# A change to a kernel

A Trainium2 kernel in Tile. Each change is traced through the code before it is run; then its result is given, and at the end why.

## The inputs

From the reference program:

~~~python
kernel_name = 'mk_decoder_preln_d2_seqx_r4_004f61'
~~~

The reference program's inputs, by name, type and shape:

~~~text
x: float32 [32, 100, 256]
ctx_768: float32 [32, 361, 192]
mask_BxS2_bk0: bool [32, 361]
mask_1x1xSxS2_bk0: bool [1, 1, 100, 361]
L0_attn_w_qkv: float32 [256, 768]
L0_attn_w_proj: float32 [256, 256]
L0_xattn_ln_x_g: float32 [192]
L0_xattn_ln_x_b: float32 [192]
L0_xattn_ln_l_g: float32 [256]
L0_xattn_ln_l_b: float32 [256]
L0_xattn_qn_g: float32 [64]
L0_xattn_kn_g: float32 [64]
L0_xattn_Wq: float32 [256, 256]
L0_xattn_Wkv: float32 [512, 192]
L0_xattn_Wlkv: float32 [512, 256]
L0_xattn_Wo: float32 [256, 256]
L0_xattn_bo: float32 [256]
L0_ffn_in_proj_w: float32 [768, 256]
L0_ffn_in_proj_b: float32 [768]
L0_ffn_out_proj_w: float32 [256, 256]
L0_ffn_out_proj_b: float32 [256]
L0_ffn_gate_w: float32 [8, 256]
L0_ffn_gate_b: float32 [8]
L0_ffn_expert_w: float32 [8, 256, 256]
L0_ffn_expert_b: float32 [8, 256]
L0_ffn_ln1_w: float32 [256]
L0_ffn_ln1_b: float32 [256]
L0_ffn_ln2_w: float32 [256]
L0_ffn_ln2_b: float32 [256]
L1_attn_wq: float32 [256, 256]
L1_attn_bq: float32 [256]
L1_attn_wk: float32 [256, 256]
L1_attn_bk: float32 [256]
L1_attn_wv: float32 [256, 256]
L1_attn_bv: float32 [256]
L1_attn_wo: float32 [256, 256]
L1_attn_bo: float32 [256]
L1_attn_w1: float32 [16, 256]
L1_attn_b1: float32 [256]
L1_attn_w2: float32 [256, 16]
L1_attn_b2: float32 [16]
L1_attn_hadamard: float32 [8, 8]
L1_attn_rot: float32 [16, 8, 3]
L1_xattn_ln_gamma: float32 [256]
L1_xattn_ln_beta: float32 [256]
L1_xattn_Wq: float32 [256, 1024]
L1_xattn_Wkv: float32 [192, 2048]
L1_xattn_Wo: float32 [1024, 256]
L1_xattn_bo: float32 [256]
L1_ffn_shared_w1: float32 [1024, 256]
L1_ffn_shared_w2: float32 [256, 1024]
L1_ffn_experts_w1: float32 [8, 1024, 256]
L1_ffn_experts_w2: float32 [8, 256, 1024]
L1_ffn_gate_w: float32 [8, 256]
~~~

## The kernel

This version passes the check below. Parts that the changes do not touch are left out, as marked.

~~~python
from contextlib import ExitStack
import numpy as np
import concourse.bass as bass
import concourse.tile as tile
from concourse import mybir
from concourse.masks import make_identity
from concourse._compat import with_exitstack
F32 = mybir.dt.float32
U8 = mybir.dt.uint8
U32 = mybir.dt.uint32
I32 = mybir.dt.int32
AF = mybir.ActivationFunctionType
ALU = mybir.AluOpType
AX = mybir.AxisListType
P = 128
B, T, D = 32, 100, 256
S2, DC = 361, 192
G = 4
NG = B // G
GT = G * T
H = 16
XH = 4
E = 8
HID = 1024
NTOK = B * T
NCH = NTOK // 128
TILES = (2 * NTOK + E * 127) // 128
ROW = D + E + 1
# ... lines 29 to 51 left out
def kernel_body(ctx: ExitStack, tc: tile.TileContext, io: dict, out: bass.AP):
# ... lines 53 to 87 left out
    def bc(ap, axis, n):
        ap = ap.unsqueeze(axis)
        shape = list(ap.shape)
        shape[axis] = n
        return ap.to_broadcast(shape)
# ... lines 93 to 99 left out
    def evac_affine(dst, src, scale=None, bias=None):
# ... lines 101 to 106 left out
        elif scale is None:
            nc.vector.tensor_scalar(dst, src, bias, None, ALU.add)
        elif bias is None:
# ... lines 110 to 177 left out
    xrows = [xpool.tile([T, G, ROW], F32, tag=f"x{g}", name=f"x{g}") for g in range(NG)]
# ... lines 179 to 204 left out
    for g in range(1, NG):
        load_x(g)
    def heads_attention(pool, w, wo, bias, norm, turn, res, fill):
        qTs, kTs, vas, sms, exs, eTs, backs, oTs, turned_ = {}, {}, {}, {}, {}, {}, {}, {}, {}
        def queries_or_keys(g, m):
# ... lines 210 to 218 left out
            if m < 2:
                for e, keep in enumerate((col("even"), col("odd"))):
# ... lines 221 to 225 left out
                    elif e == 0:
# ... lines 227 to 229 left out
            elif bias is None:
# ... lines 231 to 263 left out
            tok = slice(i * T, (i + 1) * T)
            both = [sc_tile() for _ in range(2)]
            for j in range(4):
                for r in range(4):
                    p0, c, e = 32 * r, j // 2, j % 2
                    nc.tensor.matmul(
                        both[r // 2][:T, r % 2, j * T : (j + 1) * T],
                        qTs[g][p0 : p0 + 32, e, c, tok], kTs[g][p0 : p0 + 32, c, tok],
                        start=True, stop=True,
                    )
            return both
        def masked(s, hf, ps):
            sm = pool.tile([T, 8, T], F32, tag="s", name="s", bufs=3)
            nc.vector.tensor_tensor(
                sm.rearrange("p (r j) k -> p r j k", r=2),
                ps[:T, :, :GT].rearrange("p r (j k) -> p r j k", k=T),
                bc(bc(causal, 1, 4), 1, 2), ALU.add,
            )
            sms[s, hf] = sm
        def lowered(s, hf):
            sm = sms[s, hf]
            nmx = small.tile([T, 8], F32, tag="nmx", name="nmx")
            nc.vector.tensor_reduce(nmx, sm, AX.X, ALU.max, negate=True)
            nc.gpsimd.tensor_tensor(sm, sm, bc(nmx, 2, T), ALU.add)
        def exponentials(s, hf):
            ex = pool.tile([T, 8, T], F32, tag="ex", name="ex", bufs=4)
            nc.scalar.activation(ex, sms.pop((s, hf)), AF.Exp, scale=0.25)
            exs[s, hf] = ex
        def turn_weights(s):
            for r in range(4):
                pt = mm_tile()
                for j in range(4):
                    nc.tensor.transpose(
                        pt[:T, j * T : (j + 1) * T], exs[s, r // 2][:, 4 * (r % 2) + j, :],
                        ident[:T, :T],
                    )
                eT = pool.tile([T, 4, T], F32, tag="eT", name="eT", bufs=5)
                nc.scalar.copy(eT.rearrange("p j q -> p (j q)"), pt[:T, :GT])
                eTs[s, r] = eT
            exs.pop((s, 0)), exs.pop((s, 1))
        def sums(s):
            po = mm_tile()
            for r in range(4):
                for j in range(4):
                    h0 = (8 * (j // 2) + 2 * r + j % 2) * 17
                    nc.tensor.matmul(
                        po[32 * j : 32 * j + 32, r * T : (r + 1) * T], vas[s][:, h0 : h0 + 32],
                        eTs[s, r][:, j, :], start=True, stop=True, tile_position=(0, 32 * j),
                    )
            back = pool.tile([P, GT], F32, tag="back", name="back")
            nc.scalar.copy(back, po[:, :GT])
            backs[s] = back
            vas.pop(s)
        def divided(s):
            pt = mm_tile()
            for r in range(4):
                nc.tensor.transpose(
                    pt[:T, r * P : (r + 1) * P], backs[s][:, r * T : (r + 1) * T], ident
                )
            p3 = pt[:T, :].rearrange("p (h d) -> p h d", d=32)
            rc = small.tile([T, H], F32, tag="rc", name="rc")
            nc.vector.reciprocal(rc, p3[:, :, 16])
            o = pool.tile([T, H, 16], F32, tag="o", name="o")
            nc.vector.tensor_tensor(o, p3[:, :, 0:16], bc(rc, 2, 16), ALU.mult)
            backs[s] = o
        def turn_sums(s):
            pt = mm_tile()
            for c in range(2):
                nc.tensor.transpose(
                    pt[:, c * T : (c + 1) * T],
                    backs[s][:, 8 * c : 8 * c + 8, :].rearrange("p h d -> p (h d)"),
                    ident[:T, :T],
                )
            oT = pool.tile([P, 2, T], F32, tag="oT", name="oT")
            nc.scalar.copy(oT.rearrange("p c t -> p (c t)"), pt[:, : 2 * T])
            oTs[s] = oT
            backs.pop(s)
        def output(s):
            oT = oTs.pop(s)
            ps = mm_tile()
# ... lines 344 to 350 stand in the diff
                queries_or_keys(0, m)
            values(0)
            ps = scores(0)
            for hf in range(2):
# ... lines 355 to 361 stand in the diff
                more = s + 1 < B
                if more:
                    ps = scores(s + 1)
                    masked(s + 1, 0, ps[0])
                if g < NG:
                    if i == 0:
                        turned_[g] = turn(g)
                    for m in ((0,), (1,), (2, 3), ())[i]:
                        queries_or_keys(g, m)
                if i >= 1 and g + 1 < NG:
                    norm(g + 1, i - 1)
                fill(s, 0)
                if 1 <= s <= B:
                    divided(s - 1)
# ... lines 376 to 381 stand in the diff
                if more:
                    lowered(s + 1, 1)
                    values(s + 1)
                if 1 <= s <= B:
                    turn_sums(s - 1)
                if more:
                    exponentials(s + 1, 0)
                if s < B:
                    sums(s)
                fill(s, 2)
                if 1 <= s <= B:
                    output(s - 1)
                if more:
                    exponentials(s + 1, 1)
                fill(s, 3)
    w1 = open_weights(1)
    x0_wa = w1.tile([P, 512], F32, name="x0_wa")
    nc.sync.dma_start(x0_wa, io["x0_wkv"][0:P])
    x0_wb = w1.tile([P, 512], F32, name="x0_wb")
    for e in range(2):
        nc.sync.dma_start(x0_wb[64 * e : 64 * e + 64], io["x0_wkv"][P:DC])
    x0_wl = weight(w1, "x0_wl", D, 768)
    x0_wo = weight(w1, "x0_wo", D, D)
    with tc.tile_pool(name="a0", bufs=2) as pool:
        xns = {}
        def norm(g, part):
            if part == 1:
                xns[g] = stats(xs[g], G, tag="n")
            elif part == 2:
                xn = pool.tile([T, G, D], F32, tag="xn", name="xn")
                centered(xn, xs[g], G, xns[g])
                xns[g] = xn
        def turn_group(g):
            xT = pool.tile([P, 2, GT], F32, tag="xT", name="xT", bufs=3)
            transposed(xT, xns.pop(g), tiles=mm_tile)
            return xT, xT
        def res(s, ps):
            xi = xs[s // G][:, s % G, :]
            nc.vector.tensor_tensor(xi, xi, ps, ALU.add)
        def fill(s, part):
            pass
        fill.steps = 0
        heads_attention(pool, a0_w, a0_wo, None, norm, turn_group, res, fill)
    close_weights(0)
    w2 = open_weights(2)
    f0_w = weight(w2, "f0_w", D, 768)
    f0_wo = weight(w2, "f0_wo", D, D)
    f0_wg = weight(w2, "f0_wg", D, P)
    f0_we = weight(w2, "f0_we", D, E * D)
    f0_eb = plain(w2, "f0_eb", [E, D])
    rope = plain(w2, "rope", [P, 3, T])
    kch = CCH + [(S2, T)]
    NK = S2 + T
    with tc.tile_pool(name="x0", bufs=2) as pool, tc.tile_pool(name="x0p", bufs=1) as fixed:
        cbuf, kbuf, mbuf = [], [], []
        for n in range(2):
            cb = fixed.tile([P, 3, DC], F32, tag=f"cb{n}", name=f"cb{n}")
            nc.gpsimd.memset(cb[96:128, 2, :], 0.0)
            cbuf.append(cb)
            mb = fixed.tile([T, NK], F32, tag=f"mb{n}", name=f"mb{n}")
            nc.gpsimd.memset(mb[:, S2:], 0.0)
            mbuf.append(mb)
        for n in range(3):
            kb = fixed.tile([P, 5, D], F32, tag=f"kb{n}", name=f"kb{n}")
            nc.gpsimd.memset(kb[96:128, 2:5, :], 0.0)
            kbuf.append(kb)
        gains = fixed.tile([P, 1], F32, name="gains")
        nc.vector.tensor_scalar(gains, col("x0_qg"), col("x0_kg"), -0.125, ALU.mult, ALU.mult)
        def latents(g, part):
            if part < 2:
                lns[g] = stats(xs[g], G, twice=True, tag="l", half=part, got=lns.get(g))
            else:
                ln = pool.tile([T, G, D], F32, tag="ln", name="ln", bufs=1)
                centered(ln, xs[g], G, lns[g])
                lns[g] = ln
        def latents_turned(ln):
            lnT = pool.tile([P, 2, GT], F32, tag="lnT", name="lnT")
            transposed(lnT, ln, "x0_lg", "x0_lb", tiles=mm_tile)
            return lnT
        cbs, cns, cTs, kbs, kns, vbs, kTs, exs, eTs, oTs = {}, {}, {}, {}, {}, {}, {}, {}, {}, {}
# ... lines 462 to 558 left out
        def keys_normed(b):
# ... lines 560 to 563 left out
            nc.gpsimd.tensor_tensor(
                kn_.rearrange("p k (h d) -> p (k h) d", d=64),
                kbs.pop(b).rearrange("p k (h d) -> p (k h) d", d=64), bc(rn, 2, 64), ALU.mult,
# ... lines 567 to 632 left out
        def divided(b, c):
# ... lines 634 to 637 left out
            nc.gpsimd.tensor_tensor(ex[:, two], ex[:, two], bc(rc, 2, NK), ALU.mult)
# ... lines 639 to 679 left out
        def at(b, f, *args):
            if 0 <= b < B:
                f(b, *args)
        with in_order():
# ... lines 684 to 688 left out
            latents(0, 1)
            latents(0, 2)
            context_normed(1, 0)
            lnTs[0] = latents_turned(lns.pop(0))
            for n in range(-4, B + 1):
                at(n + 6, context)
                at(n + 2, mask, 0)
                at(n + 2, squares)
                at(n + 1, keys_turned, 0)
                at(n, divided, 1)
                at(n + 1, keys_turned, 1)
                at(n - 1, output)
                at(n + 2, roots)
                at(n + 3, own_keys_values)
                for k in range(4):
                    at(n, turn_weights, k)
                at(n + 5, context_normed, 1)
                if 0 <= n + 4 < B:
                    context_turned(n + 4, 0)()
                g = (n + 4) // G + 1
                if (n + 4) % G == 3 and g < NG:
                    lnTs[g] = latents_turned(lns.pop(g))
                g = (n + 5) // G
                if (n + 5) % G >= 1 and g + 1 < NG:
                    latents(g + 1, (n + 5) % G - 1)
                at(n + 6, context_normed, 0)
                at(n + 2, keys_normed)
                at(n + 2, mask, 1)
                at(n + 3, keys_values, 0)
                at(n + 3, keys_values, 1)
                for c in range(2):
                    at(n + 1, scores, c)
                at(n, sums)
                out_ = context_turned(n + 4, 1) if 0 <= n + 4 < B else None
                at(n + 1, exponentials, 0)
                at(n, sums_out)
                at(n + 1, exponentials, 1)
                if out_:
                    out_()
                at(n + 1, divided, 0)
    def top2(pool, val, n, iota8, np_=T):
        top = small.tile([P, G, 8], F32, tag="top", name="top")
        idx = small.tile([P, G, 8], U32, tag="idx", name="idx")
        idf = small.tile([P, G, 2], F32, tag="idf", name="idf")
        hot = small.tile([P, 2, G, 8], F32, tag="hot", name="hot")
        for i in range(n):
            nc.vector.max(top[:np_, i, :], val[:, i, :])
            nc.vector.max_index(idx[:np_, i, :], top[:np_, i, :], val[:, i, :])
        nc.vector.tensor_copy(idf[:np_, :n, :], idx[:np_, :n, 0:2])
        for k in range(2):
            nc.vector.tensor_tensor(
                hot[:np_, k, :n, :], bc(iota8[:np_], 1, n),
                idf[:np_, :n, k : k + 1].to_broadcast([np_, n, 8]), ALU.is_equal,
            )
        return top, hot
    close_weights(1)
    w3 = open_weights(3)
    a1_w = weight(w3, "a1_w", D, 768)
    a1_wo = weight(w3, "a1_wo", D, D)
    a1_w1 = w3.tile([P, 2, D], F32, name="a1_w1")
    nc.gpsimd.memset(a1_w1, 0.0)
    for r in range(4):
        for e in range(2):
            p0 = 32 * r + 16 * e
            nc.sync.dma_start(a1_w1[p0 : p0 + 16, e, :], io["a1_w1"])
    a1_w2t = plain(w3, "a1_w2t", [16, D])
    a1_b2 = plain(w3, "a1_b2", [16, 1])
    a1_had = plain(w3, "a1_had", [16, 16])
    a1_hadT = plain(w3, "a1_hadT", [16, P])
    a1_rot = plain(w3, "a1_rot", [P, 16])
    a1_im = plain(w3, "a1_im", [P, P])
    a1_sum = plain(w3, "a1_sum", [P, 4, 32])
    a1_sel = plain(w3, "a1_sel", [P, 2, 32])
    with tc.tile_pool(name="f0", bufs=2) as pool:
        xls = {}
        xrTs, xlTs = {}, {}
        def norm(g, part):
            if part == 0:
                xls[g] = stats(xs[g], G, tag="n", shift=True)
            elif part == 1:
# ... lines 769 to 775 stand in the diff
                    ps = mm_tile()
                    for i in range(G):
                        nc.tensor.transpose(
# ... lines 779 to 796 stand in the diff
            xi = xls[s // G][:, s % G, :]
            nc.vector.tensor_tensor(xi, xi, ps, ALU.add)
        x1s, x1Ts, wts, accs = {}, {}, {}, {}
        parts = {}
        wt_dram = dram.tile([NG, E * GT], F32, name="wt_dram")
        def rows_of(g, part):
            xl = xls[g]
            if part == 0:
                nc.gpsimd.tensor_tensor(xl, xl, bc(row("f0_bo"), 1, G), ALU.add)
            elif part == 1:
                parts[g] = stats(xl, G, tag="r", shift=True)
            else:
                x1 = pool.tile([T, G, D], F32, tag="x1", name="x1")
                scaled(x1, xl, G, parts[g])
                x1s[g] = x1
                xls.pop(g)
        def gating(g, part):
            if part == 0:
                x1T = pool.tile([P, 2, GT], F32, tag="x1T", name="x1T")
                transposed(x1T, x1s.pop(g), "f0_ln1w", "f0_ln1b", tiles=mm_tile)
                pg = mm_tile()
                project(
                    pg[:, :GT], [f0_wg[:, c, :] for c in range(2)],
                    [x1T[:, c, :] for c in range(2)],
                )
                lgT = small.tile([E, GT], F32, tag="wtT", name="lgT", bufs=2)
                nc.scalar.activation(lgT, pg[:E, :GT], AF.Identity, bias=col("f0_gb", 0, E))
                x1Ts[g], parts[g] = x1T, lgT
                return
            if part == 1:
                lgT = parts[g]
                pg = mm_tile()
                for i in range(G):
                    nc.tensor.transpose(
                        pg[:T, i * E : (i + 1) * E], lgT[:, i * T : (i + 1) * T], ident[:E, :E]
                    )
                lg = small.tile([T, G, E], F32, tag="lg", name="lg")
                p3 = pg[:T, : G * E].rearrange("p (g e) -> p g e", e=E)
                nmx = small.tile([T, G], F32, tag="nmg", name="nmg")
                nc.vector.tensor_reduce(nmx, p3, AX.X, ALU.max, negate=True)
                nc.vector.tensor_tensor(lg, p3, bc(nmx, 2, E), ALU.add)
                nc.scalar.activation(lg, lg, AF.Exp)
                parts[g] = lg
                return
            lg = parts.pop(g)
            sm = small.tile([T, G], F32, tag="smg", name="smg")
            nc.vector.tensor_reduce(sm, lg, AX.X, ALU.add)
            nc.vector.reciprocal(sm, sm)
            gt = small.tile([T, G, E], F32, tag="gt", name="gt")
            nc.vector.tensor_tensor(gt, lg, bc(sm, 2, E), ALU.mult)
            _, hot = top2(pool, gt, G, row("iota", P))
            wt = small.tile([T, G, E], F32, tag="wt", name="wt")
            nc.vector.tensor_tensor(wt, hot[:T, 0], hot[:T, 1], ALU.add)
            nc.vector.tensor_tensor(wt, wt, gt, ALU.mult)
            wts[g] = [wt]
        def gates_turned(g):
            wt = wts[g][0]
            pw = mm_tile()
            for i in range(G):
                nc.tensor.matmul(
                    pw[:E, i * T : (i + 1) * T], wt[:, i, :], ident[:T, :T],
                    start=True, stop=True,
                )
            wtT = small.tile([E, GT], F32, tag="wtT", name="wtT", bufs=2)
            evac(wtT, pw[:E, :GT])
            nc.sync.dma_start(wt_dram[g].rearrange("(e t) -> e t", e=E), wtT)
            wts[g] = wtT
        wbs, xgs = {}, {}
        def gate(n):
            if n < E * NG:
                g, e = n // E, n % E
                wb = pool.tile([P, GT], F32, tag="wb", name="wb", bufs=3)
                nc.sync.dma_start(
                    wb, wt_dram[g : g + 1, e * GT : (e + 1) * GT].to_broadcast([P, GT])
                )
# ... lines 872 to 878 stand in the diff
            ps = mm_tile()
            at = slice(m * P, (m + 1) * P)
            if i == 0:
                nc.tensor.matmul(ps[:, :GT], f0_eb[:, at], wts[g], start=True, stop=False)
                if m == 0:
                    accs[g] = pool.tile([P, 2, GT], F32, tag="acc", name="acc", bufs=1)
            for e in range(2 * i, 2 * i + 2):
                for k in range(2):
                    nc.tensor.matmul(
                        ps[:, :GT], f0_we[:, k, e * D + m * P : e * D + (m + 1) * P],
                        xgs[E * g + e][:, k, :], start=(i > 0 and e == 2 * i and k == 0),
                        stop=(e == 2 * i + 1 and k == 1),
                    )
            acc = accs[g][:, m, :]
            nc.vector.tensor_tensor(
                acc, ps[:, :GT], x1Ts[g][:, m, :] if i == 0 else acc, ALU.add
            )
            if m == 1:
                xgs.pop(E * g + 2 * i), xgs.pop(E * g + 2 * i + 1)
        def end(g, part):
            if part == 0:
                yo = pool.tile([T, G, D], F32, tag="x1", name="yo")
                acc = accs.pop(g)
                x1Ts.pop(g)
                for i2 in range(2):
                    pt = mm_tile()
                    for i in range(2):
                        for c in range(2):
                            tok = slice((2 * i2 + i) * T, (2 * i2 + i + 1) * T)
                            nc.tensor.transpose(
                                pt[:T, i * D + c * P : i * D + (c + 1) * P], acc[:, c, tok], ident
                            )
                    nc.scalar.copy(
                        yo[:, 2 * i2 : 2 * i2 + 2, :].rearrange("p g d -> p (g d)"), pt[:T, :]
                    )
                x1s[g, "end"] = yo
            elif part == 1:
                parts[g, "end"] = stats(x1s[g, "end"], G, tag="e", shift=True)
            else:
                yo = x1s.pop((g, "end"))
                scaled(yo, yo, G, parts.pop((g, "end")))
                nc.gpsimd.tensor_tensor(yo, yo, bc(row("f0_ln2w"), 1, G), ALU.mult)
                nc.gpsimd.tensor_tensor(yo, yo, bc(row("f0_ln2b"), 1, G), ALU.add)
# ... lines 922 to 947 stand in the diff
        )
    close_weights(2)
    w4 = open_weights(4)
    x1_wq = weight(w4, "x1_wq", D, 1024)
    x1_wa = w4.tile([P, 2048], F32, name="x1_wa")
    nc.sync.dma_start(x1_wa, io["x1_wkv"][0:P])
    x1_wbk = w4.tile([P, 4, P], F32, name="x1_wbk")
    x1_wbv = w4.tile([P, 1024], F32, name="x1_wbv")
    for e in range(2):
        half = slice(64 * e, 64 * e + 64)
        nc.sync.dma_start(
            x1_wbk[half],
            io["x1_wkv"][P:DC, 0:1024].rearrange("p (m e n) -> e p m n", e=2, n=P)[e],
        )
        nc.sync.dma_start(x1_wbv[half], io["x1_wkv"][P:DC, 1024:2048])
    x1_wo = weight(w4, "x1_wo", 1024, D)
    share_psum(sc=3, mm=2)
    with tc.tile_pool(name="a1", bufs=2) as pool, tc.tile_pool(name="a1p", bufs=1) as fixed:
        cs = fixed.tile([P, 2, 16], F32, name="cs")
        for k, shift in enumerate((np.pi / 2, 0.0)):
            a = fixed.tile([P, 16], F32, tag=f"ang{k}", name=f"ang{k}")
            t = fixed.tile([P, 16], F32, tag=f"turns{k}", name=f"turns{k}")
            nc.vector.tensor_scalar(a, a1_rot, 0.5, float(shift), ALU.mult, ALU.add)
            nc.vector.tensor_scalar(
                t, a, float(1 / (2 * np.pi)), 12582912.0, ALU.mult, ALU.add
            )
            nc.vector.tensor_scalar(
                t, t, 12582912.0, float(-2 * np.pi), ALU.subtract, ALU.mult
            )
            nc.vector.tensor_tensor(a, a, t, ALU.add)
            nc.vector.tensor_scalar(a, a, 3.1415925, -3.1415925, ALU.min, ALU.max)
            nc.scalar.activation(cs[:, k], a, AF.Sin)
        w2h = fixed.tile([P, 2, 32], F32, name="w2h")
        nc.gpsimd.memset(w2h, 0.0)
        for c in range(2):
            ps = mm_tile()
            nc.tensor.matmul(
                ps[:, :16], a1_w2t[:, c * P : (c + 1) * P], a1_had, start=True, stop=True
            )
            evac(w2h[:, c, 0:16], ps[:, :16])
        ps = mm_tile()
        nc.tensor.matmul(ps[:, :1], a1_hadT, a1_b2, start=True, stop=True)
        b2h = fixed.tile([P, 1], F32, name="b2h")
        nc.vector.tensor_copy(b2h, ps[:, :1])
        xns, xTs, qks, vms, mos = {}, {}, {}, {}, {}
        def project_group(g, part):
            if part == 0:
                xns[g] = stats(xs[g], G, tag="n")
            elif part == 1:
                xn = pool.tile([T, G, D], F32, tag="xn", name="xn", bufs=1)
                centered(xn, xs[g], G, xns[g])
                xns[g] = xn
            elif part < 4:
                c = part - 2
                if c == 0:
                    xTs[g] = pool.tile([P, 2, GT], F32, tag="xT", name="xT")
                ps = mm_tile()
                for i in range(G):
                    nc.tensor.transpose(
                        ps[:, i * T : (i + 1) * T], xns[g][:, i, c * P : (c + 1) * P],
                        ident[:T, :T],
                    )
                nc.vector.tensor_copy(xTs[g][:, c, :], ps[:, :GT])
            elif part < 8:
                m = part - 4
                if m == 0:
                    qks[g] = pool.tile([P, 2, 2, GT], F32, tag="qk", name="qk")
                ps = mm_tile()
                project(
                    ps[:, :GT], [a1_w[:, k, m * P : (m + 1) * P] for k in range(2)],
                    [xTs[g][:, k, :] for k in range(2)],
                )
                nc.vector.tensor_scalar(
                    qks[g][:, m // 2, m % 2, :], ps[:, :GT],
                    col(("a1_bq", "a1_bk")[m // 2], m % 2), None, ALU.add,
                )
            elif part == 8:
                xm = pool.tile([P, 2, G], F32, tag="xm", name="xm")
                nc.vector.tensor_reduce(
                    xm, xTs[g].rearrange("p c (i t) -> p c i t", t=T), AX.X, ALU.add
                )
                vms[g] = xm
            elif part == 9:
# ... lines 1031 to 1045 left out
                nc.gpsimd.tensor_tensor(own, bc(vm, 3, 32), bc(a1_sel, 2, G), ALU.mult)
# ... lines 1047 to 1057 left out
        def first(g, m, i):
# ... lines 1059 to 1125 left out
        def attend(g, part):
# ... lines 1127 to 1157 left out
            if part == 2:
                nc.gpsimd.tensor_tensor(xs[g], xs[g], bc(row("a1_bo"), 1, G), ALU.add)
# ... lines 1160 to 1172 left out
        with in_order():
            for part in range(11):
                project_group(0, part)
            for n in range(16 * NG + 12):
                g, at = n // 16, n % 16
                if n >= 4 and n - 4 < 16 * NG:
                    second((n - 4) // 16, (n - 4) % 16 // 4, n % 4)
                if g < NG:
                    first(g, at // 4, n % 4)
                for back, f, *args in around[at]:
                    if 0 <= g + back < NG and not (f is rotated and (g + back, *args) not in ys):
# ... lines 1184 to 1200 left out
    pos = w5.tile([T, 2, B], U32, name="pos1")
    base = w5.tile([P, E], F32, name="base1")
    nc.vector.tensor_scalar(base, row("iota", P), float(RG), None, ALU.mult)
    before = w5.tile([T, 2, P], F32, name="before")
# ... lines 1205 to 1209 left out
    gated = {}
    def gating(pool, g, part):
        own = slice(g * G, (g + 1) * G)
        if part == 0:
            gated[g] = stats(xs[g], G, tag="n")
        elif part == 1:
            centered(xs[g], xs[g], G, gated[g])
# ... lines 1217 to 1219 left out
        elif part == 2:
            gT = pool.tile([P, 2, GT], F32, tag="lnT", name="gT", bufs=1)
            transposed(gT, xs[g], tiles=mm_tile)
            gated[g] = gT
        elif part == 3:
            pg = mm_tile()
            for i in range(G):
                project(
                    pg[:T, i * E : (i + 1) * E],
                    [gated[g][:, c, i * T : (i + 1) * T] for c in range(2)],
# ... lines 1230 to 1249 left out
            gated[g] = df, hots, hs, hc, hh
        elif part == 4:
            df, hots, hs, hc, hh = gated[g]
# ... lines 1253 to 1257 left out
            gates = xrows[g][:, :, D : D + E]
            nc.vector.tensor_tensor(gates, hots[:T, 0], bc(g0, 2, E), ALU.mult)
            nc.vector.tensor_tensor(hots[:T, 1], hots[:T, 1], bc(g1, 2, E), ALU.mult)
            nc.vector.tensor_tensor(gates, gates, hots[:T, 1], ALU.add)
        else:
            df, hots, hs, hc, hh = gated.pop(g)
# ... lines 1264 to 1277 left out
            nc.vector.tensor_tensor(
                at, pl[:T, :n].rearrange("p (i e) -> p i e", e=E), bc(base[:T], 1, G), ALU.add
# ... lines 1280 to 1292 left out
    with tc.tile_pool(name="x1", bufs=2) as pool, tc.tile_pool(name="x1p", bufs=1) as fixed:
# ... lines 1294 to 1410 left out
        def divided(u):
# ... lines 1412 to 1414 left out
            nc.gpsimd.tensor_tensor(ex, ex, bc(rc, 2, S2), ALU.mult)
# ... lines 1416 to 1489 left out
        NU = 4 * B
        qTs, kTs, vbs, exs, oTs, held, lns, lowered = {}, {}, {}, {}, {}, {}, {}, {}
        def part_of(n):
# ... lines 1493 to 1495 left out
            if g > 0 and 5 <= at < 9:
                gating(pool, g - 1, at - 3)
            if g + 1 < NG:
# ... lines 1499 to 1504 left out
        def norms_of(n):
            g, at = n // 16, n % 16
            if g > 0 and at in (3, 4):
                gating(pool, g - 1, at - 3)
            if g + 1 < NG and at in (5, 6):
                normed(g + 1, at - 5)
        def turn_of(n):
            if n >= 0:
                if n % 4 == 0 and n // 4 + 2 < B:
# ... lines 1514 to 1548 left out
        with in_order():
# ... lines 1550 to 1559 left out
            for part in range(3):
                finish(NG - 1, part)
# ... lines 1562 to 1598 left out
    def get(t):
        xg = blocks.tile([P, ROW], F32, tag="xg", name="xg", bufs=6)
        at = nc.sync.value_load(rows_at[0:1, t : t + 1], min_val=0, max_val=E * RG)
        load = nc.sync.dma_start(xg, sorted_dram[bass.ds(at, P), :])
# ... lines 1603 to 1610 left out
        xgs[t] = xg
    with tc.tile_pool(name="f1s", bufs=2, side="right") as pool, in_order(SP):
# ... lines 1613 to 1675 left out
        def blocks_of():
# ... lines 1677 to 1680 left out
            first = pool.tile([P, E], F32, tag="first", name="first", bufs=1)
            nc.vector.tensor_scalar(first, iota8, float(RG), None, ALU.mult)
            nc.vector.tensor_tensor(nb, base, first, ALU.subtract)
# ... lines 1684 to 1689 left out
            nc.vector.scalar_tensor_tensor(first, nb, -128.0, first, ALU.mult, ALU.add)
            le = pool.tile([P, TILES, E], F32, tag="le", name="le", bufs=1)
            nc.vector.tensor_tensor(le, bc(iota_f, 2, E), bc(end, 1, TILES), ALU.is_ge)
# ... lines 1693 to 1698 left out
            nc.vector.tensor_tensor(
                onehot, bc(iota8, 1, TILES), bc(ef, 2, E), ALU.is_equal
            )
            nc.vector.tensor_tensor(le, onehot, bc(first, 1, TILES), ALU.mult)
# ... lines 1703 to 1717 left out
        gating(pool, NG - 1, 0)
# ... lines 1719 to 1721 left out
        gating(pool, NG - 1, 1)
# ... lines 1723 to 1725 left out
        for n in range(len(units) + 2):
# ... lines 1727 to 1739 left out
            if n in (4, 8, 12, 14):
                gating(pool, NG - 1, {4: 2, 8: 3, 12: 4, 14: 5}[n])
            if n == 18:
                blocks_of()
            if n >= 16 and n % 2 == 0 and n < 32:
                nc.gpsimd.tensor_copy(pace, hTs[units[n]][0:1, 0:1])
                for k in range(2):
                    b = B - G + (n - 16) // 2
# ... lines 1748 to 1773 left out
    with tc.tile_pool(name="f1u", bufs=2, side="right") as pool, in_order(SP):
# ... lines 1775 to 1785 left out
        def first(t):
# ... lines 1787 to 1799 left out
        def second(t):
            e, hT, xg = experts_.pop(t), hgTs.pop(t), xgs.pop(t)
# ... lines 1802 to 1808 left out
            nc.vector.tensor_tensor(ge, xg[:, D : D + E], onehot[:, t, :], ALU.mult)
# ... lines 1810 to 1812 left out
            nc.gpsimd.indirect_dma_start(
                acc_dram[:, :],
                bass.IndirectOffsetOnAxis(
                    ap=xg[:, D + E : ROW].bitcast(U32), axis=0
# ... lines 1817 to 1819 left out
        for t in range(-2, TILES):
# ... lines 1821 to 1826 left out
            if 0 <= t + 1 < TILES:
                first(t + 1)
# ... lines 1829 to 1847 left out
def _layout(a):
# ... lines 1849 to 1854 left out
    rope = np.stack([cos[:, 0::2].T, sin[:, 0::2].T, sin[:, 1::2].T], axis=1).astype(f)
# ... lines 1856 to 1894 left out
    return {
# ... lines 1896 to 1900 left out
        "causal": causal, "rope": rope, "a1_sel": sel,
# ... lines 1902 to 1923 left out
def kernel(**inputs):
# ... lines 1925 to 1938 left out
    return r.results[0]["out_x"].reshape(B, T, D)
~~~

## The check

Each version is built for the chip and then run in the instruction-level simulator with its race detector on. The run must end, and the outputs must be finite and agree with the reference within bounds. A version can fail by a data race, a semaphore race, a deadlock, NaN or inf, wrong values, a read of memory that it has not written, or a refusal by the build. The simulator fills memory that was never written with NaN and refuses most reads of bytes that still belong to an earlier tile. Tile gives a tile its slot at its first write; tiles of one tag take their slots in the order in which the code first writes them, while other ready work may be reordered; a deadlock over slots is found when the kernel is built.

## Change 1, to the kernel above

~~~diff
--- before.py
+++ after.py
@@ -344,7 +344,7 @@
             project(ps[:T, :D], [oT[:, k, :] for k in range(2)], [wo[:, k, :] for k in range(2)])
             res(s, ps[:T, :D])
         with in_order():
-            for part in range(3):
+            for part in range(4):
                 norm(0, part)
             turned_[0] = turn(0)
             for m in range(4):
@@ -355,7 +355,7 @@
                 masked(0, hf, ps[hf])
                 lowered(0, hf)
                 exponentials(0, hf)
-            for part in range(3):
+            for part in range(4):
                 norm(1, part)
             for s in range(B + 1 + fill.steps):
                 g, i = s // G + 1, s % G
@@ -376,6 +376,8 @@
                 if more:
                     lowered(s + 1, 0)
                     masked(s + 1, 1, ps[1])
+                if i == 3 and g + 1 < NG:
+                    norm(g + 1, 3)
                 if s < B:
                     turn_weights(s)
                 fill(s, 1)
@@ -769,7 +771,7 @@
                 xl = pool.tile([T, G, D], F32, tag="xl", name="xl", bufs=3)
                 scaled(xl, xs[g], G, xls[g])
                 xls[g] = xl
-            else:
+            elif part == 2:
                 xl2 = xls[g].rearrange("p g (d two) -> p g d two", two=2)
                 xlT = xlTs[g] = pool.tile([P, 2, GT], F32, tag="xlT", name="xlT")
                 for c in range(2):
@@ -779,18 +781,19 @@
                             ps[:, i * T : (i + 1) * T], xl2[:, i, :, c], ident[:T, :T]
                         )
                     nc.scalar.copy(xlT[:, c, :], ps[:, :GT])
+            if part == 3:
+                xlT = xlTs[g]
                 xrT = xrTs[g] = pool.tile([P, 2, GT], F32, tag="xrT", name="xrT")
                 xwT = pool.tile([P, 2, GT], F32, tag="xwT", name="xwT", bufs=1)
                 l4, r4, w4 = (
                     x.rearrange("p c (i t) -> p c i t", t=T) for x in (xlT, xrT, xwT)
                 )
-                first = nc.vector if g < 2 else nc.gpsimd
-                first.tensor_tensor(r4, l4, bc(bc(rope[:, 0], 1, G), 1, 2), ALU.mult)
+                nc.vector.tensor_tensor(r4, l4, bc(bc(rope[:, 0], 1, G), 1, 2), ALU.mult)
                 for c in range(2):
-                    nc.gpsimd.tensor_tensor(
+                    nc.vector.tensor_tensor(
                         w4[:, c], l4[:, 1 - c], bc(rope[:, 1 + c], 1, G), ALU.mult
                     )
-                nc.gpsimd.tensor_tensor(xrT, xrT, xwT, ALU.add)
+                nc.vector.tensor_tensor(xrT, xrT, xwT, ALU.add)
         def turn_group(g):
             return xrTs.pop(g), xlTs.pop(g)
         def res(s, ps):
@@ -872,7 +875,8 @@
                 wbs[n] = wb
         def gated(n):
             if n < E * NG:
-                xg = pool.tile([P, 2, GT], F32, tag="xg", name="xg")
+                tag = "xg" if n < 2 * (B - 2 * G) else ("xg", "xlT", "xrT")[(n // 2 + 1) % 3]
+                xg = pool.tile([P, 2, GT], F32, tag=tag, name="xg")
                 nc.vector.tensor_tensor(xg, x1Ts[n // E], bc(wbs.pop(n), 1, 2), ALU.mult)
                 xgs[n] = xg
         def experts(g, i, m):
@@ -922,26 +926,33 @@
                 nc.gpsimd.tensor_tensor(xs[g], xs[g], yo, ALU.add)
         def fill(s, part):
             g, i = s // G, s % G
+            n = 2 * (s - 2 * G - 1)
+            if part % 3 == 0:
+                upto = n + part // 3 + 1
+                if s >= B:
+                    upto += 2
+                if s < B + G:
+                    upto = min(upto, E * (NG - 1) - 1)
+                while done[0] <= min(upto, E * NG - 1):
+                    gated(done[0])
+                    if done[0] % E != 5:
+                        gate(done[0] + 3)
+                    done[0] += 1
             if 1 <= g <= NG:
                 for at, f, *args in (
                     (3, rows_of, 0), (4, rows_of, 1), (6, rows_of, 2), (9, gating, 0),
-                    (10, gating, 1), (12, gating, 2), (14, gates_turned),
+                    (10, gating, 1), (11, gating, 2), (14, gates_turned),
                 ):
                     if 4 * i + part == at:
                         f(g - 1, *args)
                         if at == 14:
-                            for n in range(3 if g == 1 else 1):
-                                gate(E * (g - 1) + n)
+                            for k in range(3 if g == 1 else 1):
+                                gate(E * (g - 1) + k)
             if 3 <= g and i == 1 and part in (0, 1, 3):
                 end(g - 3, part)
-            n = 2 * (s - 2 * G - 1)
             if part in (1, 2) and 0 <= n < E * NG:
                 experts(n // E, n % E // 2, part - 1)
-            n += part // 3 + 1
-            if part % 3 == 0 and 0 <= n < E * NG:
-                gated(n)
-                if n % E != 5:
-                    gate(n + 3)
+        done = [0]
         fill.steps = 2 * G + 1
         heads_attention(
             pool, f0_w, f0_wo, ("f0_bq", "f0_bk", "f0_bv"), norm, turn_group, res, fill
~~~

### Trace

1. The diff, hunk by hunk.
   - Prologue of `heads_attention`: `norm(0, part)` now runs for parts 0 to 3.
   - The same for `norm(1, part)`.
   - Main loop: `norm(g + 1, 3)` is added at `i == 3`, after `masked(s + 1, 1, ps[1])`.
   - f0 `norm`: `else` becomes `elif part == 2`. The rope work becomes part 3, with all four tensor_tensor calls on `nc.vector`. Tags xlT, xrT and xwT.
   - `gated`: from n = 48 on, the tag rotates over xg, xlT and xrT.
   - `fill`: gated/gate move to the top, driven by the counter `done`, with two extra units of lead for `s >= B` and a cap for `s < B + G`. `gating` part 2 moves from 12 to 11. Loop variable n becomes k.

2. Part 3 in the two callers. In the a0 `norm` the branches are `part == 1` and `part == 2`, so 0 and 3 do nothing. In f0, part 2 sets `xlTs[g]` and part 3 reads it. In the loop g = s // 4 + 1. At s = 1, 2, 3 the calls are norm(2, 0), norm(2, 1), norm(2, 2), and norm(2, 3) follows later in s = 3. At s = 4, `turned_[2] = turn(2)` pops `xrTs` and `xlTs`, both already set. The last pass is s = 23, giving norm(7, 2) and norm(7, 3), with turn(7) at s = 24. Every dictionary read has its writer before it.

3. Operands on VectorE. The inputs xlT, rope, xrT and xwT are all SBUF fp32 and start at partition 0, so the two inputs share a quadrant. The first multiply already ran on VectorE for g < 2 with the same 4-D views. The final add works in place on xrT at equal offsets. Nothing illegal appears here; the Trainium skill warns against two SBUF inputs in different quadrants, and these are not.

4. The counter, early trips. fill.steps = 2·4 + 1 = 9, so s runs 0 to 41, and n = 2(s − 9).
   - s = 7 part 2 (4·3 + 2 = 14, g = 1): gates_turned(0) and gate(0), gate(1), gate(2).
   - s = 8 part 3: n = −2, upto = 0: gated(0), then gate(3).
   - s = 9 part 0: upto = 1: gated(1).
   - s = 11 part 0: upto = 5: gated(5), and `done[0] % E != 5` holds back gate(8).
   - s = 11 part 2: gates_turned(1), then gate(8).
   - s = 11 part 3: gated(6), then gate(9), which reads `wt_dram[1]` after its write.
   So the rule that gate(done + 3) comes after the group's gates_turned depends on gated(6) of a group falling at part 3 of the step whose part 2 turns the next group's gates.

5. A middle trip, s = 31. n = 44. Part 2 has g = 7, i = 3: gates_turned(6) writes `wt_dram[6]`, then gate(48). Part 3: upto = 46: gated(46), then gate(49), which reads `wt_dram[6]`. The order still holds.

6. The new tags. Is a slot asked for while its holder waits on a later instruction? At n = 48, (24 + 1) % 3 = 1, so 48 and 49 use xlT. 50 and 51 use xrT, 52 and 53 use xg, 54 and 55 use xlT, 56 and 57 use xrT. Each tag has two slots by the pool's bufs=2. The last group's xlT and xrT are produced at s = 23, and `queries_or_keys` for g = 7 ends at s = 26. `values(s + 1)` ends at s = 30; its lines are left out, but no call for a further group exists. gated(48) comes at s = 32. xg 52 comes at s = 33 part 3, after experts at s = 32 has used 46 and 47. xlT 54 comes at s = 34 part 3, after experts at s = 33 used 48 and 49. No cycle shows.

7. The tail of the counter, where the lead is two more.
   - s = 32: n = 46. Part 0: upto = 47 + 2 = 49: gated(47), gate(50), gated(48), gate(51), gated(49), gate(52). Part 3: upto = 50: gated(50), gate(53).
   - s = 33: n = 48, upto = 51, then 52. gate(54), gate(55).
   - s = 34: n = 50. Part 0: upto = 53: gated(53); 53 % 8 = 5, so gate(56) is held back. Part 3: upto = 50 + 2 + 2 = 54, and the cap E·(NG − 1) − 1 = 55 does not bite. gated(54) runs. 54 % 8 = 6, so gate(57) runs too.

8. What does gate(57) read? 57 // 8 = 7 and 57 % 8 = 1, so its source is `wt_dram[g : g + 1, e * GT : (e + 1) * GT]`, row 7, columns 400 to 799. The only writer in the printed code is `nc.sync.dma_start(wt_dram[g].rearrange("(e t) -> e t", e=E), wtT)` in `gates_turned(7)`. That call needs g − 1 = 7 with 4·i + part = 14, which is s = 35 part 2. s = 34 part 3 comes before that in program order.

9. Does any line close this? The cap limits gated to 55 until s = 36, so group 7's `gated` calls wait for the gates. It does not limit `gate(done[0] + 3)`, and the only guard inside `gate` is `n < E * NG`, 57 < 64. At s = 35 part 0, gated(55) also runs gate(58), columns 800 to 1199, again before s = 35 part 2. Before the change, gated(54) fell at s = 35 part 3, after gates_turned(7).

10. Can scheduling rescue it? Dependencies follow the order in which accesses are written: the read comes first, so the later store to row 7 is ordered behind the reads, a write-after-read edge. The reads therefore get bytes nobody wrote in this kernel. `wt_dram` is one tile with a separate row per group, so no earlier group fills row 7. It is not a race, because the pair is ordered, only the wrong way round.

11. Consequence. The loads of `wb` for 57 and 58 read the fill NaN. At s = 36 part 0, gated(56) and gated(57) run; gated(57) multiplies `x1Ts[7]` by that tile. Slots for wb: 57 and 58 live, 56 takes the third, so no stall precedes the read.

12. Remaining places. `gating` part 2 at 11 still follows part 1 at 10 and precedes 14. `done` is bound before `heads_attention` is called. x1Ts[6], written at s = 30, precedes gated(48).

13. Weighing. One fault stands and is certain on every schedule: gate(57) and gate(58) load rows of `wt_dram[7]` before its only store. It should be met first as a read of never-written memory; NaN in the output is its later sign. The forecast is a failure of that kind.

Verdict before the run: it reads memory that it has not written, or goes out of bounds (chance of passing: 4 in 100).

### Result

The version produced NaN or inf.

~~~text
NonfiniteError: wt_dram_9551 has 51200 nan elements, 100%
~~~

## Trying a fix

Steps 8 and 9 found this: `gate(57)` and `gate(58)` precede `gates_turned(7)`. The message's 51200 elements, 100% NaN, are one broadcast read of `wt_dram`: P times GT, 128 times 400. Those two gates must wait for the store, as `gate(56)` already does.

~~~diff
--- before.py
+++ after.py
@@ -936,5 +936,5 @@
                 while done[0] <= min(upto, E * NG - 1):
                     gated(done[0])
-                    if done[0] % E != 5:
+                    if done[0] % E != 5 and done[0] not in (E * (NG - 1) - 2, E * (NG - 1) - 1):
                         gate(done[0] + 3)
                     done[0] += 1
@@ -947,5 +947,5 @@
                         f(g - 1, *args)
                         if at == 14:
-                            for k in range(3 if g == 1 else 1):
+                            for k in range(3 if g in (1, NG) else 1):
                                 gate(E * (g - 1) + k)
             if 3 <= g and i == 1 and part in (0, 1, 3):
~~~

After `gated(53)` to `gated(55)`, all three `wb` slots are free in program order. At s = 35 part 2 the store comes first, then gates 56, 57 and 58; `gated(56)` follows at s = 36. Each gate is still issued once and in rising order. The rotated tags wait only on earlier experts. Remaining risk: the left-out consumers of xlT and xrT, or a hidden space total. Chance of passing: 88 in 100.

The patched version passed the check.

The pass confirms that holding `gate(57)` and `gate(58)` until after the store cures the fault; the patched version was not run on a chip. The needed store-before-load is added. Given up is the earlier issue of those two loads; the lead of `gated` stays. The forecast's "The rotated tags wait only on earlier experts" is false: tiles 48 to 51 take slots of xlT and xrT whose earlier holders are the attention's operands.

## Why change 1 failed

A load from a DRAM tile must come after its row's store in the code, because the tracked dependencies follow the order in which the accesses are written. A bound on `gated` does not bound a load issued three units ahead of it. Before the change the same `!= 5` rule sufficed, since gated(54) fell only at s = 35 part 3, after the store. A chip would be harmed too: tiles 57 and 58 would hold whatever the DRAM held before.

The trace in hindsight. The forecast before the run named the fault rightly but not the kind of failure: it gave a read of memory not written, and the check reported NaN or inf. Steps 7 to 9 hold and decide the case. Step 13's "It should be met first as a read of never-written memory" is false as to the kind reported: the check met the fault as NaN in the load itself, before the output. The result bears out step 10: the read did get unwritten bytes. The patched version removes this fault, and its pass in the simulator leaves the rotation of tags in step 6 without an objection there. Step 6 rested partly on left-out lines, in `values`.

To carry over. When a change lets a prefetching counter run further ahead, recount at the last groups each load the counter triggers against the step that stores its row; a cap on the consumer does not cap a load issued three units ahead of it.
